# A change to a kernel

A Trainium2 kernel in Tile for eight cores. Each change is traced through the code before it is run; then its result is given, and at the end why.

## The inputs

From the reference program:

~~~python
kernel_name = 'mk_xattn_ffn_d1_seqx_r8_928edb'
~~~

The reference program's inputs, by name, type and shape, before any split over the cores:

~~~text
x: bfloat16 [4, 256, 512]
ctx_4096: bfloat16 [4, 1601, 512]
L0_xattn_Wq: bfloat16 [512, 512]
L0_xattn_Wk: bfloat16 [512, 128]
L0_xattn_Wv: bfloat16 [512, 128]
L0_xattn_Wo: bfloat16 [512, 512]
L0_ffn_gate_w: bfloat16 [16, 512]
L0_ffn_u: bfloat16 [896, 512]
L0_ffn_g: bfloat16 [896, 512]
L0_ffn_d: bfloat16 [512, 896]
~~~

## The kernel

This version passes the check below.

~~~python
import numpy as np
import ml_dtypes
from contextlib import ExitStack
from concourse import mybir
BF = mybir.dt.bfloat16
F32 = mybir.dt.float32
I32 = mybir.dt.int32
ACT = mybir.ActivationFunctionType
ALU = mybir.AluOpType
AX = mybir.AxisListType
NK = 1601
NT = 13
NQ = 64
NCH = 2
def input_shard_spec():
    return {
        "x": (("core_a", "core_b"), "hbm", None),
        "ctx_4096": (("core_a", "core_b"), None, None),
    }
def kernel(tc, ins, outs):
    nc = tc.nc
    x = ins["x"][0]
    ctx = ins["ctx_4096"][0]
    Wq, Wk, Wv, Wo = (ins["L0_xattn_" + n] for n in ("Wq", "Wk", "Wv", "Wo"))
    gw, uw, gg, dw = (ins["L0_ffn_" + n] for n in ("gate_w", "u", "g", "d"))
    out = outs[0]
    mask_np = np.zeros((128, 8), np.float32)
    for g in range(8):
        mask_np[g * 16:(g + 1) * 16, g] = 0.25
    sel_np = np.zeros((16, 896), np.float32)
    for e in range(16):
        sel_np[e, e * 56:(e + 1) * 56] = 0.5
    mask_d = nc.inline_tensor(mask_np, name="c_mask")
    ident_d = nc.inline_tensor(np.eye(128, dtype=np.float32).astype(ml_dtypes.bfloat16), name="c_ident")
    sel_d = nc.inline_tensor(sel_np.astype(ml_dtypes.bfloat16), name="c_sel")
    with ExitStack() as es:
        cp = es.enter_context(tc.sbuf_pool(name="const", bufs=1))
        wp = es.enter_context(tc.sbuf_pool(name="work", bufs=2))
        ep = es.enter_context(tc.sbuf_pool(name="expp", bufs=3))
        ps = es.enter_context(tc.psum_pool(name="psc", bufs=2))
        pv = es.enter_context(tc.psum_pool(name="ppv", bufs=1))
        pm = es.enter_context(tc.psum_pool(name="pmi", bufs=1))
        x_s = cp.tile([128, 512], BF, name="x_s")
        x_r = cp.tile([64, NCH, 512], BF, name="x_r")
        ctxT = cp.tile([128, 4, 1664], BF, name="ctxT")
        wq_s = cp.tile([128, 4, 512], BF, name="wq_s")
        wk_s = cp.tile([128, 4, 128], BF, name="wk_s")
        wv_s = cp.tile([128, 4, 128], BF, name="wv_s")
        wo_s = cp.tile([128, 4, 512], BF, name="wo_s")
        gT = cp.tile([128, 4, 896], BF, name="gT")
        uT = cp.tile([128, 4, 896], BF, name="uT")
        dT = cp.tile([128, 7, 512], BF, name="dT")
        gwT = cp.tile([128, 4, 16], BF, name="gwT")
        mask = cp.tile([128, 8], F32, name="mask")
        ident = cp.tile([128, 128], BF, name="ident")
        sel = cp.tile([16, 896], BF, name="sel")
        kT = cp.tile([128, NT * 128], BF, name="kT")
        vx = cp.tile([128, NT, 8, 17], BF, name="vx")
        qz = cp.tile([128, NCH, 8, 4, NQ], BF, name="qz")
        nc.sync.dma_start(out=x_s[:], in_=x)
        nc.scalar.dma_start(out=wq_s[:], in_=Wq.rearrange("(c p) n -> p c n", p=128))
        nc.scalar.dma_start(out=wk_s[:], in_=Wk.rearrange("(c p) n -> p c n", p=128))
        nc.scalar.dma_start(out=wv_s[:], in_=Wv.rearrange("(c p) n -> p c n", p=128))
        nc.gpsimd.dma_start(out=ident[:], in_=ident_d[:, :])
        nc.gpsimd.dma_start(out=mask[:], in_=mask_d[:, :])
        for a, b in ((0, 512), (512, 1024), (1024, 1600)):
            nc.sync.dma_start_transpose(out=ctxT[:, :, a:b], in_=ctx[a:b, :])
        with nc.allow_non_contiguous_dma(reason="one key"):
            nc.gpsimd.dma_start(out=ctxT[:, :, 1600:1601], in_=ctx[1600:1601, :].rearrange("o (c p) -> p c o", p=128))
        nc.gpsimd.dma_start(out=x_r[:], in_=x.rearrange("(c q) n -> q c n", q=NQ))
        nc.gpsimd.dma_start(out=sel[:], in_=sel_d[:, :])
        for t in range(2):
            for r2 in range(2):
                nc.gpsimd.dma_start(
                    out=wo_s[:, t * 2 + r2, :],
                    in_=Wo[t * 256:(t + 1) * 256, :].rearrange("(a r d) n -> r a d n", r=2, d=16)[r2],
                )
        nc.sync.dma_start_transpose(out=gwT[:], in_=gw[:, :])
        nc.sync.dma_start_transpose(out=gT[:], in_=gg[:, :])
        nc.sync.dma_start_transpose(out=uT[:], in_=uw[:, :])
        nc.sync.dma_start_transpose(out=dT[:], in_=dw[:, :])
        nc.gpsimd.memset(vx[:], 1.0)
        nc.gpsimd.memset(vx[:, NT - 1], 0.0)
        nc.gpsimd.memset(vx[0:NK - (NT - 1) * 128, NT - 1, :, 16:17], 1.0)
        nc.gpsimd.memset(kT[:, NK:], 0.0)
        def layernorm(dst, src, p):
            st = wp.tile([p, 6], F32, name="ln_st")
            mv = wp.tile([p, 2], F32, name="ln_mv")
            y = wp.tile([p, 1], F32, name="ln_y")
            a = wp.tile([p, 1], F32, name="ln_a")
            v = wp.tile([p, 1], F32, name="ln_v")
            nc.vector.bn_stats(out=st[:], in_=src)
            nc.vector.bn_aggr(out=mv[:], in_=st[:])
            nc.vector.tensor_scalar(out=v[:], in0=mv[:, 1:2], scalar1=1e-5, scalar2=None, op0=ALU.add)
            nc.vector.tensor_scalar(out=y[:].bitcast(I32), in0=v[:].bitcast(I32), scalar1=1, scalar2=None,
                                    op0=ALU.logical_shift_right)
            nc.vector.tensor_scalar(out=y[:].bitcast(I32), in0=y[:].bitcast(I32), scalar1=-1.0,
                                    scalar2=float(0x5F3759DF), op0=ALU.mult, op1=ALU.add)
            for _ in range(3):
                nc.vector.scalar_tensor_tensor(out=a[:], in0=y[:], scalar=v[:], in1=y[:], op0=ALU.mult, op1=ALU.mult)
                nc.vector.tensor_scalar(out=a[:], in0=a[:], scalar1=-0.5, scalar2=1.5, op0=ALU.mult, op1=ALU.add)
                nc.vector.tensor_tensor(out=y[:], in0=y[:], in1=a[:], op=ALU.mult)
            nc.vector.tensor_scalar(out=dst, in0=src, scalar1=mv[:, 0:1], scalar2=y[:], op0=ALU.subtract, op1=ALU.mult)
        xn = cp.tile([128, 512], BF, name="xn")
        xnT = cp.tile([128, 4, 128], BF, name="xnT")
        layernorm(xn[:], x_s[:], 128)
        tp = ps.tile([128, 1536], F32, name="sc")
        tpb = tp[:, 0:256].bitcast(BF)
        for c in range(4):
            nc.tensor.transpose(tpb[:, c * 128:(c + 1) * 128], xn[:, c * 128:(c + 1) * 128], ident[:])
        nc.vector.tensor_copy(xnT[:].rearrange("p c q -> p (c q)"), tpb)
        wqp = cp.tile([128, 4, 4, 8, 16], BF, name="wqp")
        for c in range(4):
            src = wq_s[:, c, :].rearrange("p (g r d) -> p r g d", g=8, r=4)
            (nc.scalar.copy if c < 2 else nc.gpsimd.tensor_copy)(wqp[:, c], src)
        qp = pm.tile([128, 4, 128], F32, name="misc")
        for r in range(4):
            for c in range(4):
                lhs = wqp[:, c, r].rearrange("p g d -> p (g d)")
                nc.tensor.matmul(qp[:, r, :], lhs, xnT[:, c, :], start=(r == 0 and c == 0), stop=(c == 3),
                                 skip_group_check=True)
        for ch in range(NCH):
            for g in range(8):
                nc.vector.tensor_scalar(out=qz[:, ch, g], in0=qp[:, :, ch * NQ:(ch + 1) * NQ],
                                        scalar1=mask[:, g:g + 1], scalar2=None, op0=ALU.mult)
        for a, b in ((0, 512), (512, 1024), (1024, 1536), (1536, NK)):
            kp = ps.tile([128, 1536], F32, name="sc")
            for c in range(4):
                nc.tensor.matmul(kp[:, 0:b - a], wk_s[:, c, :], ctxT[:, c, a:b], start=(c == 0), stop=(c == 3))
            nc.scalar.copy(kT[:, a:b], kp[:, 0:b - a])
            for t in range(a // 128, (b + 127) // 128):
                n = min(128, NK - t * 128)
                o = 512 + (t - a // 128) * 128
                for c in range(4):
                    nc.tensor.matmul(kp[0:n, o:o + 128], ctxT[:, c, t * 128:t * 128 + n], wv_s[:, c, :],
                                     start=(t == a // 128 and c == 0), stop=(c == 3), skip_group_check=True)
            n = min(128, b - a)
            m = (b - a + 127) // 128
            nc.vector.tensor_copy(
                vx[0:n, a // 128:a // 128 + m, :, 0:16],
                kp[0:n, 512:512 + m * 128].rearrange("p (t g d) -> p t g d", t=m, g=8))
        evers = []
        for ch in range(NCH):
            acc = pv.tile([128, 8, 2, 17], F32, name="acc")
            banks = [(t, s) for t in range(NT) for s in range(4)]
            first = True
            for i in range(0, len(banks), 3):
                grp = banks[i:i + 3]
                sc = ps.tile([128, 1536], F32, name="sc")
                for k, (t, s) in enumerate(grp):
                    nc.tensor.matmul(sc[:, k * 512:(k + 1) * 512], kT[:, t * 128:(t + 1) * 128],
                                     qz[:, ch, 2 * s:2 * s + 2].rearrange("p g r q -> p (g r q)"),
                                     start=True, stop=True)
                ex = ep.tile([128, 1536], BF, name="ex")
                w = len(grp) * 512
                nc.scalar.activation(ex[:, 0:w], sc[:, 0:w], ACT.Exp)
                for k, (t, s) in enumerate(grp):
                    for j in range(2):
                        for rr in range(2):
                            o = k * 512 + j * 256 + rr * 128
                            nc.tensor.matmul(acc[:, 2 * s + j, rr, :], ex[:, o:o + 128], vx[:, t, 2 * s + j, :],
                                             start=first, stop=(t == NT - 1), skip_group_check=True)
                            first = False
            rd = wp.tile([128, 8, 2, 1], F32, name="rd")
            at = wp.tile([128, 8, 2, 16], BF, name="at")
            nc.vector.reciprocal(rd[:], acc[:, :, :, 16:17])
            nc.vector.tensor_tensor(out=at[:], in0=acc[:, :, :, 0:16], in1=rd[:].to_broadcast([128, 8, 2, 16]),
                                    op=ALU.mult)
            aT = wp.tile([128, 2, 128], BF, name="aT")
            tp = pm.tile([128, 512], F32, name="misc")
            tpb = tp[:, 0:128].bitcast(BF)
            for t in range(2):
                nc.tensor.transpose(tpb[:, t * 128:(t + 1) * 128],
                                    at[:, t * 4:(t + 1) * 4].rearrange("p g r d -> p (g r d)"), ident[:])
            nc.vector.tensor_copy(aT[:].rearrange("p t q -> p (t q)"), tpb)
            op = pm.tile([64, 512], F32, name="misc")
            for k in range(4):
                t, r2 = k // 2, k % 2
                nc.tensor.matmul(op[:], aT[:, t, r2 * 64:(r2 + 1) * 64], wo_s[:, k, :], start=(k == 0), stop=(k == 3))
            x1 = wp.tile([64, 512], F32, name="x1")
            nc.vector.tensor_tensor(out=x1[:], in0=op[:], in1=x_r[:, ch, :], op=ALU.add)
            x2f = wp.tile([64, 512], F32, name="x2f")
            x2 = wp.tile([64, 512], BF, name="x2")
            x2l = wp.tile([64, 512], BF, name="x2l")
            layernorm(x2f[:], x1[:], 64)
            nc.vector.tensor_copy(x2[:], x2f[:])
            nc.vector.tensor_tensor(out=x2l[:], in0=x2f[:], in1=x2[:], op=ALU.subtract)
            x2T = wp.tile([128, 4, 64], BF, name="x2T")
            tp = pm.tile([128, 512], F32, name="misc")
            tpb = tp[:, 0:128].bitcast(BF)
            for c in range(4):
                nc.tensor.transpose(tpb[:, c * 64:(c + 1) * 64], x2[:, c * 128:(c + 1) * 128], ident[0:64, 0:64])
            nc.vector.tensor_copy(x2T[:].rearrange("p c q -> p (c q)"), tpb)
            x2lT = wp.tile([128, 4, 64], BF, name="x2lT")
            tp = pm.tile([128, 512], F32, name="misc")
            tpb = tp[:, 0:128].bitcast(BF)
            for c in range(4):
                nc.tensor.transpose(tpb[:, c * 64:(c + 1) * 64], x2l[:, c * 128:(c + 1) * 128], ident[0:64, 0:64])
            nc.vector.tensor_copy(x2lT[:].rearrange("p c q -> p (c q)"), tpb)
            lp = pm.tile([128, 512], F32, name="misc")
            for c in range(4):
                nc.tensor.matmul(lp[0:64, 0:16], x2T[:, c, :], gwT[:, c, :], start=(c == 0), stop=False)
            for c in range(4):
                nc.tensor.matmul(lp[0:64, 0:16], x2lT[:, c, :], gwT[:, c, :], start=False, stop=(c == 3))
            lg = wp.tile([64, 16], F32, name="lg")
            nc.vector.tensor_copy(lg[:], lp[0:64, 0:16])
            m8 = wp.tile([64, 8], F32, name="m8")
            nc.vector.max(out=m8[:], in_=lg[:])
            sel2 = wp.tile([64, 16], F32, name="sel2")
            nc.vector.tensor_scalar(out=sel2[:], in0=lg[:], scalar1=m8[:, 1:2], scalar2=None, op0=ALU.is_ge)
            nc.vector.tensor_scalar(out=lg[:], in0=lg[:], scalar1=m8[:, 0:1], scalar2=None, op0=ALU.subtract)
            ee = wp.tile([64, 16], F32, name="ee")
            nc.scalar.activation(ee[:], lg[:], ACT.Exp)
            ws = wp.tile([64, 1], F32, name="ws")
            nc.vector.tensor_tensor(out=ee[:], in0=ee[:], in1=sel2[:], op=ALU.mult)
            nc.vector.reduce_sum(out=ws[:], in_=ee[:], axis=AX.X)
            nc.vector.reciprocal(ws[:], ws[:])
            wb = wp.tile([64, 16], BF, name="wb")
            nc.vector.tensor_scalar(out=wb[:], in0=ee[:], scalar1=ws[:], scalar2=None, op0=ALU.mult)
            wtp = pm.tile([128, 512], F32, name="misc")
            nc.tensor.transpose(wtp[0:16, 0:32].bitcast(BF), wb[:], ident[0:64, 0:64])
            wT = wp.tile([16, 64], BF, name="wT")
            nc.vector.tensor_copy(wT[:], wtp[0:16, 0:32].bitcast(BF))
            wbp = pm.tile([128, 512], F32, name="misc")
            for m in range(7):
                nc.tensor.matmul(wbp[:, m * 64:(m + 1) * 64], sel[:, m * 128:(m + 1) * 128], wT[:],
                                 start=(m == 0), stop=True, skip_group_check=True)
            wB = wp.tile([128, 448], F32, name="wB")
            nc.vector.tensor_copy(wB[:], wbp[:, 0:448])
            hT = wp.tile([128, 7, 64], BF, name="hT")
            for m0, m1 in ((0, 4), (4, 7)):
                gp = pm.tile([128, 512], F32, name="misc")
                nm = m1 - m0
                fst = True
                for k, wt in enumerate((gT, uT)):
                    for m in range(m0, m1):
                        o = k * 256 + (m - m0) * 64
                        for c in range(4):
                            nc.tensor.matmul(gp[:, o:o + 64], wt[:, c, m * 128:(m + 1) * 128], x2T[:, c, :],
                                             start=fst, stop=(c == 3), skip_group_check=True)
                            fst = False
                n = nm * 64
                th = wp.tile([128, 256], F32, name="th")
                nc.scalar.activation(th[:, 0:n], gp[:, 0:n], ACT.Tanh, scale=0.5)
                nc.vector.scalar_tensor_tensor(out=th[:, 0:n], in0=th[:, 0:n], scalar=1.0, in1=gp[:, 0:n],
                                               op0=ALU.add, op1=ALU.mult)
                nc.vector.tensor_tensor(out=th[:, 0:n], in0=th[:, 0:n], in1=gp[:, 256:256 + n], op=ALU.mult)
                nc.vector.tensor_tensor(out=hT[:, m0:m1].rearrange("p m q -> p (m q)"), in0=th[:, 0:n],
                                        in1=wB[:, m0 * 64:m1 * 64], op=ALU.mult)
            dp = pm.tile([64, 512], F32, name="misc")
            for m in range(7):
                nc.tensor.matmul(dp[:], hT[:, m, :], dT[:, m, :], start=(m == 0), stop=(m == 6))
            res = cp.tile([64, 512], BF, name=f"res{ch}")
            nc.vector.tensor_tensor(out=res[:], in0=dp[:], in1=x1[:], op=ALU.add)
            every = cp.tile([64, 8, 512], BF, name=f"every{ch}")
            with tc.collective(replica_groups=[list(range(8))], shared_outs=[every[:]], sems=1) as cc:
                (recv,) = cc.sems
                inc = cc.remote_dma_broadcast_einops(every[:], res[:], remote_sem=recv, repeat="R p f -> S p R f")
                cc.wait_inc(recv, inc, acquire=[every[:]])
            nc.sync.dma_start(
                out=out.rearrange("b (h c q) n -> c q (b h) n", h=2, c=NCH)[ch], in_=every[:])
~~~

## The check

Each version is built for the chip and then run in the instruction-level simulator with its race detector on. The run must end, and the outputs must be finite and agree with the reference within bounds. A version can fail by a data race, a semaphore race, a deadlock, NaN or inf, wrong values, a read of memory that it has not written, or a refusal by the build. The simulator fills memory that was never written with NaN and refuses most reads of bytes that still belong to an earlier tile. Tile gives a tile its slot at its first write; tiles of one tag take their slots in the order in which the code first writes them, while other ready work may be reordered; a deadlock over slots is found when the kernel is built.

## Change 1, to the kernel above

~~~diff
--- before.py
+++ after.py
@@ -32,6 +32,7 @@
         sel_np[e, e * 56:(e + 1) * 56] = 0.5
     mask_d = nc.inline_tensor(mask_np, name="c_mask")
     ident_d = nc.inline_tensor(np.eye(128, dtype=np.float32).astype(ml_dtypes.bfloat16), name="c_ident")
+    identf_d = nc.inline_tensor(np.eye(64, dtype=np.float32), name="c_identf")
     sel_d = nc.inline_tensor(sel_np.astype(ml_dtypes.bfloat16), name="c_sel")
     with ExitStack() as es:
         cp = es.enter_context(tc.sbuf_pool(name="const", bufs=1))
@@ -44,6 +45,7 @@
         x_r = cp.tile([64, NCH, 512], BF, name="x_r")
         ctxT = cp.tile([128, 4, 1664], BF, name="ctxT")
         wq_s = cp.tile([128, 4, 512], BF, name="wq_s")
+        wqp = cp.tile([128, 4, 4, 8, 16], BF, name="wqp")
         wk_s = cp.tile([128, 4, 128], BF, name="wk_s")
         wv_s = cp.tile([128, 4, 128], BF, name="wv_s")
         wo_s = cp.tile([128, 4, 512], BF, name="wo_s")
@@ -53,22 +55,28 @@
         gwT = cp.tile([128, 4, 16], BF, name="gwT")
         mask = cp.tile([128, 8], F32, name="mask")
         ident = cp.tile([128, 128], BF, name="ident")
+        identf = cp.tile([64, 64], F32, name="identf")
         sel = cp.tile([16, 896], BF, name="sel")
         kT = cp.tile([128, NT * 128], BF, name="kT")
         vx = cp.tile([128, NT, 8, 17], BF, name="vx")
         qz = cp.tile([128, NCH, 8, 4, NQ], BF, name="qz")
+        xn = cp.tile([128, 512], BF, name="xn")
+        xnT = cp.tile([128, 4, 128], BF, name="xnT")
+        CUT = ((0, 384), (384, 768), (768, 1152), (1152, 1600))
         nc.sync.dma_start(out=x_s[:], in_=x)
+        nc.scalar.dma_start(out=wk_s[:], in_=Wk.rearrange("(c p) n -> p c n", p=128))
         nc.scalar.dma_start(out=wq_s[:], in_=Wq.rearrange("(c p) n -> p c n", p=128))
-        nc.scalar.dma_start(out=wk_s[:], in_=Wk.rearrange("(c p) n -> p c n", p=128))
         nc.scalar.dma_start(out=wv_s[:], in_=Wv.rearrange("(c p) n -> p c n", p=128))
+        nc.scalar.preload_act_table(ACT.Exp)
         nc.gpsimd.dma_start(out=ident[:], in_=ident_d[:, :])
         nc.gpsimd.dma_start(out=mask[:], in_=mask_d[:, :])
-        for a, b in ((0, 512), (512, 1024), (1024, 1600)):
+        for a, b in CUT:
             nc.sync.dma_start_transpose(out=ctxT[:, :, a:b], in_=ctx[a:b, :])
         with nc.allow_non_contiguous_dma(reason="one key"):
             nc.gpsimd.dma_start(out=ctxT[:, :, 1600:1601], in_=ctx[1600:1601, :].rearrange("o (c p) -> p c o", p=128))
         nc.gpsimd.dma_start(out=x_r[:], in_=x.rearrange("(c q) n -> q c n", q=NQ))
         nc.gpsimd.dma_start(out=sel[:], in_=sel_d[:, :])
+        nc.gpsimd.dma_start(out=identf[:], in_=identf_d[:, :])
         for t in range(2):
             for r2 in range(2):
                 nc.gpsimd.dma_start(
@@ -83,6 +91,7 @@
         nc.gpsimd.memset(vx[:, NT - 1], 0.0)
         nc.gpsimd.memset(vx[0:NK - (NT - 1) * 128, NT - 1, :, 16:17], 1.0)
         nc.gpsimd.memset(kT[:, NK:], 0.0)
+        es.enter_context(tc.manual_schedule(engines={mybir.EngineType.PE, mybir.EngineType.Activation, mybir.EngineType.DVE}))
         def layernorm(dst, src, p):
             st = wp.tile([p, 6], F32, name="ln_st")
             mv = wp.tile([p, 2], F32, name="ln_mv")
@@ -91,171 +100,296 @@
             v = wp.tile([p, 1], F32, name="ln_v")
             nc.vector.bn_stats(out=st[:], in_=src)
             nc.vector.bn_aggr(out=mv[:], in_=st[:])
-            nc.vector.tensor_scalar(out=v[:], in0=mv[:, 1:2], scalar1=1e-5, scalar2=None, op0=ALU.add)
-            nc.vector.tensor_scalar(out=y[:].bitcast(I32), in0=v[:].bitcast(I32), scalar1=1, scalar2=None,
-                                    op0=ALU.logical_shift_right)
-            nc.vector.tensor_scalar(out=y[:].bitcast(I32), in0=y[:].bitcast(I32), scalar1=-1.0,
-                                    scalar2=float(0x5F3759DF), op0=ALU.mult, op1=ALU.add)
-            for _ in range(3):
+            nc.vector.tensor_scalar(out=v[:], in0=mv[:, 1:2], scalar1=1e-5, scalar2=0.5, op0=ALU.add, op1=ALU.mult)
+            nc.vector.tensor_scalar(out=y[:].bitcast(I32), in0=v[:].bitcast(I32), scalar1=-0.5,
+                                    scalar2=float(0x5F3759DF - (1 << 22)), op0=ALU.mult, op1=ALU.add)
+            for _ in range(2):
                 nc.vector.scalar_tensor_tensor(out=a[:], in0=y[:], scalar=v[:], in1=y[:], op0=ALU.mult, op1=ALU.mult)
-                nc.vector.tensor_scalar(out=a[:], in0=a[:], scalar1=-0.5, scalar2=1.5, op0=ALU.mult, op1=ALU.add)
-                nc.vector.tensor_tensor(out=y[:], in0=y[:], in1=a[:], op=ALU.mult)
+                nc.vector.scalar_tensor_tensor(out=y[:], in0=a[:], scalar=1.5, in1=y[:], op0=ALU.subtract, op1=ALU.mult)
             nc.vector.tensor_scalar(out=dst, in0=src, scalar1=mv[:, 0:1], scalar2=y[:], op0=ALU.subtract, op1=ALU.mult)
-        xn = cp.tile([128, 512], BF, name="xn")
-        xnT = cp.tile([128, 4, 128], BF, name="xnT")
+        def qproj(ch, q0):
+            qp = pm.tile([128, 512], F32, name="misc")[:, 0:4 * NQ].rearrange("p (r q) -> p r q", r=4)
+            for r in range(4):
+                for c in range(4):
+                    nc.tensor.matmul(qp[:, r, :], wqp[:, c, r].rearrange("p g d -> p (g d)"), xnT[:, c, q0:q0 + NQ],
+                                     start=(r == 0 and c == 0), stop=(c == 3), skip_group_check=True)
+            return qp
+        def qmask(ch, qp, g, eng):
+            if eng == "a":
+                nc.scalar.mul(qz[:, ch, g], qp, mask[:, g:g + 1])
+            else:
+                nc.vector.tensor_scalar(out=qz[:, ch, g], in0=qp, scalar1=mask[:, g:g + 1], scalar2=None, op0=ALU.mult)
+        def kproj(pool, name, a, b, eng):
+            kp = pool.tile([128, 512], F32, name=name)
+            for c in range(4):
+                nc.tensor.matmul(kp[:, 0:b - a], wk_s[:, c, :], ctxT[:, c, a:b], start=(c == 0), stop=(c == 3))
+            eng(kT[:, a:b], kp[:, 0:b - a])
+        def vproj(pool, name, t0, t1):
+            vp = pool.tile([128, 512], F32, name=name)
+            n = min(128, NK - t0 * 128)
+            for t in range(t0, t1):
+                o = (t - t0) * 128
+                for c in range(4):
+                    nc.tensor.matmul(vp[0:n, o:o + 128], ctxT[:, c, t * 128:t * 128 + n], wv_s[:, c, :],
+                                     start=(t == t0 and c == 0), stop=(c == 3), skip_group_check=True)
+            nc.vector.tensor_copy(vx[0:n, t0:t1, :, 0:16],
+                                  vp[0:n, 0:(t1 - t0) * 128].rearrange("p (t g d) -> p t g d", t=t1 - t0, g=8))
         layernorm(xn[:], x_s[:], 128)
+        for c in range(4):
+            src = wq_s[:, c, :].rearrange("p (g r d) -> p r g d", g=8, r=4)
+            (nc.scalar.copy if c < 2 else nc.gpsimd.tensor_copy)(wqp[:, c], src)
+        kproj(pv, "acc", 0, 384, nc.scalar.copy)
         tp = ps.tile([128, 1536], F32, name="sc")
         tpb = tp[:, 0:256].bitcast(BF)
         for c in range(4):
             nc.tensor.transpose(tpb[:, c * 128:(c + 1) * 128], xn[:, c * 128:(c + 1) * 128], ident[:])
         nc.vector.tensor_copy(xnT[:].rearrange("p c q -> p (c q)"), tpb)
-        wqp = cp.tile([128, 4, 4, 8, 16], BF, name="wqp")
-        for c in range(4):
-            src = wq_s[:, c, :].rearrange("p (g r d) -> p r g d", g=8, r=4)
-            (nc.scalar.copy if c < 2 else nc.gpsimd.tensor_copy)(wqp[:, c], src)
-        qp = pm.tile([128, 4, 128], F32, name="misc")
-        for r in range(4):
-            for c in range(4):
-                lhs = wqp[:, c, r].rearrange("p g d -> p (g d)")
-                nc.tensor.matmul(qp[:, r, :], lhs, xnT[:, c, :], start=(r == 0 and c == 0), stop=(c == 3),
-                                 skip_group_check=True)
-        for ch in range(NCH):
+        qp0 = qproj(0, 0)
+        for g in range(8):
+            qmask(0, qp0, g, "a" if g == 1 else "v")
+        vproj(pv, "acc", 0, 3)
+        def bg0():
+            for i in range(1, 4):
+                a, b = i * 384, (i + 1) * 384
+                kproj(pm, "misc", a, b, nc.vector.tensor_copy)
+                yield
+                vproj(pm, "misc", i * 3, i * 3 + 3)
+                yield
+            kproj(pm, "misc", 1536, NK, nc.vector.tensor_copy)
+            vproj(pm, "misc", 12, 13)
+            yield
+            qp = qproj(1, NQ)
             for g in range(8):
-                nc.vector.tensor_scalar(out=qz[:, ch, g], in0=qp[:, :, ch * NQ:(ch + 1) * NQ],
-                                        scalar1=mask[:, g:g + 1], scalar2=None, op0=ALU.mult)
-        for a, b in ((0, 512), (512, 1024), (1024, 1536), (1536, NK)):
-            kp = ps.tile([128, 1536], F32, name="sc")
-            for c in range(4):
-                nc.tensor.matmul(kp[:, 0:b - a], wk_s[:, c, :], ctxT[:, c, a:b], start=(c == 0), stop=(c == 3))
-            nc.scalar.copy(kT[:, a:b], kp[:, 0:b - a])
-            for t in range(a // 128, (b + 127) // 128):
-                n = min(128, NK - t * 128)
-                o = 512 + (t - a // 128) * 128
-                for c in range(4):
-                    nc.tensor.matmul(kp[0:n, o:o + 128], ctxT[:, c, t * 128:t * 128 + n], wv_s[:, c, :],
-                                     start=(t == a // 128 and c == 0), stop=(c == 3), skip_group_check=True)
-            n = min(128, b - a)
-            m = (b - a + 127) // 128
-            nc.vector.tensor_copy(
-                vx[0:n, a // 128:a // 128 + m, :, 0:16],
-                kp[0:n, 512:512 + m * 128].rearrange("p (t g d) -> p t g d", t=m, g=8))
-        evers = []
-        for ch in range(NCH):
-            acc = pv.tile([128, 8, 2, 17], F32, name="acc")
-            banks = [(t, s) for t in range(NT) for s in range(4)]
-            first = True
-            for i in range(0, len(banks), 3):
-                grp = banks[i:i + 3]
-                sc = ps.tile([128, 1536], F32, name="sc")
-                for k, (t, s) in enumerate(grp):
-                    nc.tensor.matmul(sc[:, k * 512:(k + 1) * 512], kT[:, t * 128:(t + 1) * 128],
-                                     qz[:, ch, 2 * s:2 * s + 2].rearrange("p g r q -> p (g r q)"),
-                                     start=True, stop=True)
-                ex = ep.tile([128, 1536], BF, name="ex")
-                w = len(grp) * 512
-                nc.scalar.activation(ex[:, 0:w], sc[:, 0:w], ACT.Exp)
-                for k, (t, s) in enumerate(grp):
-                    for j in range(2):
-                        for rr in range(2):
-                            o = k * 512 + j * 256 + rr * 128
-                            nc.tensor.matmul(acc[:, 2 * s + j, rr, :], ex[:, o:o + 128], vx[:, t, 2 * s + j, :],
-                                             start=first, stop=(t == NT - 1), skip_group_check=True)
-                            first = False
+                qmask(1, qp, g, "v")
+            yield
+        def tail(ch, acc, final):
+            nbank = [0]
+            cur = [None]
+            def bank():
+                if not final:
+                    return pm.tile([128, 512], F32, name="misc")
+                if nbank[0] >= 6:
+                    nbank[0] += 1
+                    return (pv if nbank[0] == 7 else pm).tile([128, 512], F32, name="acc" if nbank[0] == 7 else "misc")
+                if nbank[0] % 3 == 0:
+                    cur[0] = ps.tile([128, 1536], F32, name="sc")
+                b = cur[0][:, (nbank[0] % 3) * 512:(nbank[0] % 3 + 1) * 512]
+                nbank[0] += 1
+                return b
+            copy2 = nc.scalar.copy if final else nc.vector.tensor_copy
             rd = wp.tile([128, 8, 2, 1], F32, name="rd")
             at = wp.tile([128, 8, 2, 16], BF, name="at")
-            nc.vector.reciprocal(rd[:], acc[:, :, :, 16:17])
-            nc.vector.tensor_tensor(out=at[:], in0=acc[:, :, :, 0:16], in1=rd[:].to_broadcast([128, 8, 2, 16]),
+            accv = acc[:, 0:272].rearrange("p (g r d) -> p g r d", g=8, r=2)
+            nc.vector.reciprocal(rd[:], accv[:, :, :, 16:17])
+            nc.vector.tensor_tensor(out=at[:], in0=accv[:, :, :, 0:16], in1=rd[:].to_broadcast([128, 8, 2, 16]),
                                     op=ALU.mult)
+            if final:
+                xp = bank()
+                nc.tensor.matmul(xp[0:64, :], ident[0:64, 0:64], x_r[:, ch, :], start=True, stop=False,
+                                 skip_group_check=True)
+            yield
+            yield
             aT = wp.tile([128, 2, 128], BF, name="aT")
-            tp = pm.tile([128, 512], F32, name="misc")
+            tp = bank()
             tpb = tp[:, 0:128].bitcast(BF)
             for t in range(2):
                 nc.tensor.transpose(tpb[:, t * 128:(t + 1) * 128],
                                     at[:, t * 4:(t + 1) * 4].rearrange("p g r d -> p (g r d)"), ident[:])
-            nc.vector.tensor_copy(aT[:].rearrange("p t q -> p (t q)"), tpb)
-            op = pm.tile([64, 512], F32, name="misc")
+                copy2(aT[:, t], tpb[:, t * 128:(t + 1) * 128])
+            yield
+            yield
+            if not final:
+                xp = bank()
             for k in range(4):
                 t, r2 = k // 2, k % 2
-                nc.tensor.matmul(op[:], aT[:, t, r2 * 64:(r2 + 1) * 64], wo_s[:, k, :], start=(k == 0), stop=(k == 3))
-            x1 = wp.tile([64, 512], F32, name="x1")
-            nc.vector.tensor_tensor(out=x1[:], in0=op[:], in1=x_r[:, ch, :], op=ALU.add)
+                nc.tensor.matmul(xp[0:64, :], aT[:, t, r2 * 64:(r2 + 1) * 64], wo_s[:, k, :],
+                                 start=(k == 0 and not final), stop=(k == 3), skip_group_check=True)
+            if final:
+                x1 = xp[0:64, :]
+            else:
+                x1t = wp.tile([64, 512], F32, name="x1")
+                nc.vector.tensor_tensor(out=x1t[:], in0=xp[0:64, :], in1=x_r[:, ch, :], op=ALU.add)
+                x1 = x1t[:]
             x2f = wp.tile([64, 512], F32, name="x2f")
-            x2 = wp.tile([64, 512], BF, name="x2")
-            x2l = wp.tile([64, 512], BF, name="x2l")
-            layernorm(x2f[:], x1[:], 64)
-            nc.vector.tensor_copy(x2[:], x2f[:])
-            nc.vector.tensor_tensor(out=x2l[:], in0=x2f[:], in1=x2[:], op=ALU.subtract)
+            layernorm(x2f[:], x1, 64)
+            if final:
+                ob = bank()
+                for h in range(2):
+                    nc.tensor.matmul(ob[h * 64:h * 64 + 64, 0:256], ident[0:64, 0:64],
+                                     x_r[:, ch, h * 256:(h + 1) * 256], start=True, stop=False, skip_group_check=True)
+                for k in range(4):
+                    t, r2 = k // 2, k % 2
+                    for h in range(2):
+                        nc.tensor.matmul(ob[h * 64:h * 64 + 64, 0:256], aT[:, t, r2 * 64:(r2 + 1) * 64],
+                                         wo_s[:, k, h * 256:(h + 1) * 256], start=False, stop=False,
+                                         skip_group_check=True)
+            for _ in range(4):
+                yield
             x2T = wp.tile([128, 4, 64], BF, name="x2T")
-            tp = pm.tile([128, 512], F32, name="misc")
-            tpb = tp[:, 0:128].bitcast(BF)
+            x2lT = wp.tile([128, 4, 64], BF, name="x2lT")
+            tp = bank()
             for c in range(4):
-                nc.tensor.transpose(tpb[:, c * 64:(c + 1) * 64], x2[:, c * 128:(c + 1) * 128], ident[0:64, 0:64])
-            nc.vector.tensor_copy(x2T[:].rearrange("p c q -> p (c q)"), tpb)
-            x2lT = wp.tile([128, 4, 64], BF, name="x2lT")
-            tp = pm.tile([128, 512], F32, name="misc")
-            tpb = tp[:, 0:128].bitcast(BF)
-            for c in range(4):
-                nc.tensor.transpose(tpb[:, c * 64:(c + 1) * 64], x2l[:, c * 128:(c + 1) * 128], ident[0:64, 0:64])
-            nc.vector.tensor_copy(x2lT[:].rearrange("p c q -> p (c q)"), tpb)
-            lp = pm.tile([128, 512], F32, name="misc")
-            for c in range(4):
-                nc.tensor.matmul(lp[0:64, 0:16], x2T[:, c, :], gwT[:, c, :], start=(c == 0), stop=False)
-            for c in range(4):
-                nc.tensor.matmul(lp[0:64, 0:16], x2lT[:, c, :], gwT[:, c, :], start=False, stop=(c == 3))
-            lg = wp.tile([64, 16], F32, name="lg")
-            nc.vector.tensor_copy(lg[:], lp[0:64, 0:16])
+                nc.tensor.transpose(tp[:, c * 64:(c + 1) * 64], x2f[:, c * 128:(c + 1) * 128], identf[:])
+            v2, v2l = (w[:].rearrange("p c q -> p (c q)") for w in (x2T, x2lT))
+            copy2(v2, tp[:, 0:256])
+            nc.vector.tensor_tensor(out=v2l, in0=tp[:, 0:256], in1=v2, op=ALU.subtract)
+            yield
+            yield
+            lp = bank()
+            for j, w in enumerate((x2T, x2lT)):
+                for c in range(4):
+                    nc.tensor.matmul(lp[0:64, 0:16], w[:, c, :], gwT[:, c, :], start=(j == 0 and c == 0),
+                                     stop=(j == 1 and c == 3), skip_group_check=True)
+            lg = lp[0:64, 0:16]
             m8 = wp.tile([64, 8], F32, name="m8")
-            nc.vector.max(out=m8[:], in_=lg[:])
-            sel2 = wp.tile([64, 16], F32, name="sel2")
-            nc.vector.tensor_scalar(out=sel2[:], in0=lg[:], scalar1=m8[:, 1:2], scalar2=None, op0=ALU.is_ge)
-            nc.vector.tensor_scalar(out=lg[:], in0=lg[:], scalar1=m8[:, 0:1], scalar2=None, op0=ALU.subtract)
+            nm = wp.tile([64, 1], F32, name="nm")
             ee = wp.tile([64, 16], F32, name="ee")
-            nc.scalar.activation(ee[:], lg[:], ACT.Exp)
+            em = wp.tile([64, 16], F32, name="em")
             ws = wp.tile([64, 1], F32, name="ws")
-            nc.vector.tensor_tensor(out=ee[:], in0=ee[:], in1=sel2[:], op=ALU.mult)
-            nc.vector.reduce_sum(out=ws[:], in_=ee[:], axis=AX.X)
+            wb = wp.tile([64, 16], BF, name="wb")
+            nc.vector.max(out=m8[:], in_=lg)
+            nc.vector.tensor_scalar(out=nm[:], in0=m8[:, 0:1], scalar1=-1.0, scalar2=None, op0=ALU.mult)
+            nc.scalar.activation(ee[:], lg, ACT.Exp, bias=nm[:])
+            nc.vector.scalar_tensor_tensor(out=em[:], in0=lg, scalar=m8[:, 1:2], in1=ee[:], op0=ALU.is_ge,
+                                           op1=ALU.mult, accum_out=ws[:])
             nc.vector.reciprocal(ws[:], ws[:])
-            wb = wp.tile([64, 16], BF, name="wb")
-            nc.vector.tensor_scalar(out=wb[:], in0=ee[:], scalar1=ws[:], scalar2=None, op0=ALU.mult)
-            wtp = pm.tile([128, 512], F32, name="misc")
-            nc.tensor.transpose(wtp[0:16, 0:32].bitcast(BF), wb[:], ident[0:64, 0:64])
-            wT = wp.tile([16, 64], BF, name="wT")
-            nc.vector.tensor_copy(wT[:], wtp[0:16, 0:32].bitcast(BF))
-            wbp = pm.tile([128, 512], F32, name="misc")
-            for m in range(7):
-                nc.tensor.matmul(wbp[:, m * 64:(m + 1) * 64], sel[:, m * 128:(m + 1) * 128], wT[:],
-                                 start=(m == 0), stop=True, skip_group_check=True)
-            wB = wp.tile([128, 448], F32, name="wB")
-            nc.vector.tensor_copy(wB[:], wbp[:, 0:448])
+            nc.vector.tensor_scalar(out=wb[:], in0=em[:], scalar1=ws[:], scalar2=None, op0=ALU.mult)
+            yield
+            yield
+            def gu(b, o, wt, m0, m1, fst):
+                for m in range(m0, m1):
+                    for c in range(4):
+                        nc.tensor.matmul(b[:, o + (m - m0) * 64:o + (m - m0 + 1) * 64], wt[:, c, m * 128:(m + 1) * 128],
+                                         x2T[:, c, :], start=fst, stop=(c == 3), skip_group_check=True)
+                        fst = False
+            def gatew():
+                wtp = bank() if not final else lp
+                wtb = wtp[0:16, 64:96].bitcast(BF)
+                nc.tensor.transpose(wtb, wb[:], ident[0:64, 0:64])
+                wT = wp.tile([16, 64], BF, name="wT")
+                copy2(wT[:], wtb)
+                return wT
+            def gateb(wT):
+                wbp = bank()
+                for m in range(7):
+                    nc.tensor.matmul(wbp[:, m * 64:(m + 1) * 64], sel[:, m * 128:(m + 1) * 128], wT[:],
+                                     start=(m == 0), stop=True, skip_group_check=True)
+                wB = wp.tile([128, 448], BF, name="wB")
+                copy2(wB[:], wbp[:, 0:448])
+                return wB
             hT = wp.tile([128, 7, 64], BF, name="hT")
-            for m0, m1 in ((0, 4), (4, 7)):
-                gp = pm.tile([128, 512], F32, name="misc")
-                nm = m1 - m0
-                fst = True
-                for k, wt in enumerate((gT, uT)):
+            if final:
+                halves = ((0, 4), (4, 7))
+                gb = []
+                for m0, m1 in halves:
+                    b = bank()
+                    gu(b, 0, gT, m0, m1, True)
+                    gu(b, 256, uT, m0, m1, False)
+                    gb.append((b, b))
+                    if m0 == 0:
+                        wT = gatew()
+                wB = gateb(wT)
+            else:
+                wT = gatew()
+                yield
+                wB = gateb(wT)
+                yield
+                halves = ((0, 2), (2, 4), (4, 6), (6, 7))
+                gb = [None] * 4
+            dp = None
+            for i, (m0, m1) in enumerate(halves):
+                n = (m1 - m0) * 64
+                if final:
+                    g_, u_ = gb[i][0][:, 0:n], gb[i][1][:, 256:256 + n]
+                else:
+                    b = bank()
+                    gu(b, 0, gT, m0, m1, True)
+                    yield
+                    gu(b, 256, uT, m0, m1, False)
+                    g_, u_ = b[:, 0:n], b[:, 256:256 + n]
+                th = wp.tile([128, 256], F32, name="th")
+                uw_ = wp.tile([128, 256], F32, name="uw")
+                nc.scalar.activation(th[:, 0:n], g_, ACT.Tanh, scale=0.5)
+                nc.vector.tensor_tensor(out=uw_[:, 0:n], in0=u_, in1=wB[:, m0 * 64:m1 * 64], op=ALU.mult)
+                nc.vector.scalar_tensor_tensor(out=th[:, 0:n], in0=th[:, 0:n], scalar=1.0, in1=g_,
+                                               op0=ALU.add, op1=ALU.mult)
+                nc.vector.tensor_tensor(out=hT[:, m0:m1].rearrange("p m q -> p (m q)"), in0=th[:, 0:n],
+                                        in1=uw_[:, 0:n], op=ALU.mult)
+                if final:
                     for m in range(m0, m1):
-                        o = k * 256 + (m - m0) * 64
-                        for c in range(4):
-                            nc.tensor.matmul(gp[:, o:o + 64], wt[:, c, m * 128:(m + 1) * 128], x2T[:, c, :],
-                                             start=fst, stop=(c == 3), skip_group_check=True)
-                            fst = False
-                n = nm * 64
-                th = wp.tile([128, 256], F32, name="th")
-                nc.scalar.activation(th[:, 0:n], gp[:, 0:n], ACT.Tanh, scale=0.5)
-                nc.vector.scalar_tensor_tensor(out=th[:, 0:n], in0=th[:, 0:n], scalar=1.0, in1=gp[:, 0:n],
-                                               op0=ALU.add, op1=ALU.mult)
-                nc.vector.tensor_tensor(out=th[:, 0:n], in0=th[:, 0:n], in1=gp[:, 256:256 + n], op=ALU.mult)
-                nc.vector.tensor_tensor(out=hT[:, m0:m1].rearrange("p m q -> p (m q)"), in0=th[:, 0:n],
-                                        in1=wB[:, m0 * 64:m1 * 64], op=ALU.mult)
-            dp = pm.tile([64, 512], F32, name="misc")
-            for m in range(7):
-                nc.tensor.matmul(dp[:], hT[:, m, :], dT[:, m, :], start=(m == 0), stop=(m == 6))
-            res = cp.tile([64, 512], BF, name=f"res{ch}")
-            nc.vector.tensor_tensor(out=res[:], in0=dp[:], in1=x1[:], op=ALU.add)
-            every = cp.tile([64, 8, 512], BF, name=f"every{ch}")
+                        for h in range(2):
+                            nc.tensor.matmul(ob[h * 64:h * 64 + 64, 0:256], hT[:, m, :],
+                                             dT[:, m, h * 256:(h + 1) * 256], start=False, stop=(m == 6),
+                                             skip_group_check=True)
+                else:
+                    yield
+                    yield
+            if not final:
+                dp = bank()
+                for m in range(7):
+                    nc.tensor.matmul(dp[0:64, :], hT[:, m, :], dT[:, m, :], start=(m == 0), stop=(m == 6))
+                    if m % 2 == 1:
+                        yield
+                res = cp.tile([64, 512], BF, name="res0")
+                nc.vector.tensor_tensor(out=res[:], in0=dp[0:64, :], in1=x1, op=ALU.add)
+                yield
+            else:
+                res = cp.tile([128, 256], BF, name="res1")
+                nc.vector.tensor_copy(res[:, 0:128], ob[:, 0:128])
+                nc.scalar.copy(res[:, 128:256], ob[:, 128:256])
+            P, F = (128, 256) if final else (64, 512)
+            every = cp.tile([P, 8, F], BF, name=f"every{ch}")
             with tc.collective(replica_groups=[list(range(8))], shared_outs=[every[:]], sems=1) as cc:
                 (recv,) = cc.sems
                 inc = cc.remote_dma_broadcast_einops(every[:], res[:], remote_sem=recv, repeat="R p f -> S p R f")
                 cc.wait_inc(recv, inc, acquire=[every[:]])
-            nc.sync.dma_start(
-                out=out.rearrange("b (h c q) n -> c q (b h) n", h=2, c=NCH)[ch], in_=every[:])
+            ov = out.rearrange("b (h c q) n -> c q (b h) n", h=2, c=NCH)[ch]
+            if final:
+                nc.sync.dma_start(out=ov[:, :, 0:256], in_=every[0:64])
+                nc.scalar.dma_start(out=ov[:, :, 256:512], in_=every[64:128])
+            else:
+                nc.sync.dma_start(out=ov, in_=every[:])
+            yield
+        banks = []
+        for ch in range(NCH):
+            for T in range(4):
+                banks += [(ch, 3 * T + j, s) for s in range(4) for j in range(3)]
+            banks += [(ch, 12, s) for s in range(4)]
+        groups = [banks[i:i + 3] for i in range(0, len(banks), 3)]
+        def scores(grp):
+            sc = ps.tile([128, 1536], F32, name="sc")
+            for k, (ch, t, s) in enumerate(grp):
+                nc.tensor.matmul(sc[:, k * 512:(k + 1) * 512], kT[:, t * 128:(t + 1) * 128],
+                                 qz[:, ch, 2 * s:2 * s + 2].rearrange("p g r q -> p (g r q)"), start=True, stop=True)
+            return sc
+        bg = bg0()
+        pend = [scores(groups[0]), scores(groups[1])]
+        accs = [None, None]
+        for i, grp in enumerate(groups):
+            sc = pend.pop(0)
+            w = len(grp) * 512
+            ex = ep.tile([128, 1536], BF, name="ex")
+            nc.scalar.activation(ex[:, 0:w], sc[:, 0:w], ACT.Exp)
+            if i + 2 < len(groups):
+                pend.append(scores(groups[i + 2]))
+            for k, (ch, t, s) in enumerate(grp):
+                first = accs[ch] is None
+                if first:
+                    accs[ch] = pv.tile([128, 512], F32, name="acc")
+                for j in range(2):
+                    for rr in range(2):
+                        o = k * 512 + j * 256 + rr * 128
+                        a = ((2 * s + j) * 2 + rr) * 17
+                        nc.tensor.matmul(accs[ch][:, a:a + 17], ex[:, o:o + 128], vx[:, t, 2 * s + j, :],
+                                         start=first, stop=(t == NT - 1), skip_group_check=True)
+                        first = False
+                if ch == 0 and t == 12 and s == 3:
+                    for _ in bg:
+                        pass
+                    bg = tail(0, accs[0], False)
+                    next(bg)
+            next(bg, None)
+        for _ in bg:
+            pass
+        for _ in tail(1, accs[1], True):
+            pass
~~~

### Trace

1. Hunks in order.
 - `identf_d`/`identf`: fp32 64x64 identity, loaded on gpsimd.
 - `wqp`, `xn`, `xnT` are allocated earlier, in `cp`.
 - `CUT` has four context ranges, the wk load moves ahead of wq, and an Exp table preload is added.
 - `manual_schedule` covers PE, Activation and DVE.
 - `layernorm` gets a halved v, one fused seed and two Newton trips.
 - `qproj`, `qmask`, `kproj` and `vproj` are helpers on tags "misc" and "acc". `bg0` and `tail` are generators interleaved with the score groups.
 - The tail has PSUM residual sums, an fp32 transpose, fused gate weights and a bf16 `wB`. The final half uses `ob` with two column halves and `res1` [128,256].
 - The final output leaves in two DMAs.

2. `CUT`: (0,384), (384,768), (768,1152), (1152,1600) gives 384, 384, 384 and 448 rows, all multiples of 16. Destination starts are 768, 1536 and 2304 bytes, all multiples of 32. Column 1600 still comes from the gpsimd DMA. All transposes are on sync, so there is one transposing stream.

3. `layernorm`. With v = X/2, bits(X) = bits(v) + 2^23, so half of it adds 2^22. The constant `0x5F3759DF - (1 << 22)` with -0.5*bits(v) is the same seed. Does the sign survive? `(a - 1.5) * y` flips it each trip. Trip 1 gives a negative y, trip 2 has a = y*v*y positive and flips y back. Two trips end positive. Error goes from about 3e-2 to about 2e-3 to about 5e-6. This is a common factor per row, so it does not reorder the gate logits.

4. PSUM space: "sc" is 2 slots of 3 banks = 6, "acc" 1 and "misc" 1, in all 8 banks. It fits exactly.

5. Are keys and values ready when used? `next(bg, None)` closes each trip; `scores(groups[i+2])` comes before it. T=0 is groups 0-3, T=1 is 4-7, T=2 is 8-11, T=3 is 12-15, and t=12 is group 16 plus the first bank of 17.
 - Scores of group 4 are written in trip 2. The kproj of 384:768 ran at the end of trip 0, vproj 3-5 at the end of trip 1.
 - Scores of group 8 are in trip 6; kproj 768:1152 ran in trip 2.
 - Scores of group 12 are in trip 10; kproj ran in trip 4.
 - Group 16 is in trip 14; the t=12 step ran in trip 6. Group 17 needs `qz` of ch 1 in trip 15; the `qproj(1, NQ)` step ran in trip 7.
 Every read follows its writer. `kT[:, NK:]` and the zero rows of `vx` come from the earlier gpsimd memsets.

6. Can the fixed order lock a slot?
 - "sc": the initial `tp` is freed by the copy to `xnT`. Groups 0 and 1 are pending. In trip i the Exp read of slot i precedes scores i+2, which reuses it.
 - "acc": kproj, then its copy; vproj, then its copy; then `accs[0]`. Bank index 51 is (0,12,3), k=0 of group 17. There `bg` is drained, and `next(bg)` emits `reciprocal` and `tensor_tensor`, the only readers of `accs[0]`. Only then does k=1 write `accs[1]`.
 - "misc" in `bg0`: each tile is read by its vector copies before the next is written.
 - "misc" in `tail(0)`: tp, copy; xp, add into `x1t`; tp, copy and subtract; lp, last read by `scalar_tensor_tensor`; wtp, copy; wbp, copy; four b tiles, each last read by the `th` product; dp, read by `res`. No tile is touched after its successor's first write.

7. Final `bank()`: xp 0, tp 1, ob 2 in one sc tile; x2f transpose 3, lp 4, first b 5 in the second. The seventh call has `nbank` 6, becomes 7 and takes "acc", whose `accs[1]` readers were emitted at the top of the tail. The eighth, `wbp`, takes "misc", free since `res0`. `gatew` reuses `lp`. There are eight calls and eight banks, with no ninth.

8. Written bits in xp: the identity matmul with `start=True` sets x_r, and the aT matmuls have `start` False because `k == 0 and not final` is false. The transpose between them goes to another bank, so its clearing does not touch xp. x1 = x + attention output holds.

9. Written bits in ob: h=0 starts on partitions 0-63, h=1 on 64-127. The Trainium skill's PSUM page says a start clears the bank only in the quadrants written. The second start therefore leaves h=0 alone. The aT and hT products add with `start=False`, and nothing else is written to that bank. The row tile starts at 0 throughout, and column tiles are 0 and 64. The operands start at partition 0, so the placement is legal.

10. `lp` reuse: `wtb = lp[0:16, 64:96]` holds 64 bf16. The transpose clears the bank's bits but not its data, and no further matmul adds to `lp`. Logit reads precede it through `wb`. Aligned pairs with an even count are correct.

11. Bank collisions: `res[:, 0:128]` on DVE and `res[:, 128:256]` on ACT read one bank, as do Tanh and the `uw_` product. Different engines on the same bank of one tensor are serialized by the framework. `xp` is in bank 0 and `ob` in bank 2 of their tile: different banks.

12. Operands. `tensor_tensor(v2l, tp, v2)` and the gate `scalar_tensor_tensor` each have one PSUM input. The fp32 transpose has fp32 data, identity and output. `nc.scalar.mul` takes a [128,1] fp32 scale. No gpsimd operand is in PSUM.

13. Gate: ee = exp(lg - max), em = (lg >= second) * ee. Does `accum_out=ws` sum, or fold with op1 = mult? A product would be zero for masked entries and `reciprocal` would give inf. The printed lines do not say, and the Trainium skill does not say for this call; it describes DVE's accumulator as serving fused reduction. A sum is the reading the code needs. This stays open as a small risk.

14. Tanh identity: (1+tanh(g/2))*g*u*0.5w, with 0.5 in `sel`. The product is regrouped but equal; bf16 `wB` adds about 0.4% at most, ahead of a bf16 hT.

15. Output: `res1` partition 64h+q holds columns 256h to 256h+255. `every[0:64]` goes to columns 0:256 and `every[64:128]` to 256:512, which matches. `res1`, `every1` and the collective's semaphore are separate from the first half's. `wait_inc` acquires `every` before both DMAs.

16. Weighing: no ordering, slot or bit fault was found. The riskiest new access is the `ob` accumulation with two starts in one bank, closed by the `h * 64` output ranges in disjoint quadrants. For slots, `next(bg)` before `accs[1]` closes the "acc" chain. The leftover doubt is the `accum_out` reduction and unseen builder calls. The forecast is a pass.

Verdict before the run: it passes the check (chance of passing: 80 in 100).

### Result

The version passed the check.

## Why change 1 passed

A near version deadlocked:

~~~text
concourse.bass_interp.DeadlockException: Deadlock detected!
Tile sc_1238 (needed by I-1239, InstMatmult from kernel.py::259) is waiting for a slot of tag 'sc' (without tag= or offset=, a tile's tag is its name) of pool 'psc' (bufs=2); all of that tag's slots are held by sc_1137, sc_1175.
If the tiles on a line above must be live at the same time, raise bufs= for their tag or give some of them another tag.
Core 0, ins I-1240, InstMatmult from kernel.py::259 deadlocked waiting for instruction I-1239, InstMatmult from kernel.py::259 to start in instruction I-1240
[cut]
~~~

From that version to this one:

~~~diff
--- before.py
+++ after.py
@@ -169,4 +169,7 @@
                 if not final:
                     return pm.tile([128, 512], F32, name="misc")
+                if nbank[0] >= 6:
+                    nbank[0] += 1
+                    return (pv if nbank[0] == 7 else pm).tile([128, 512], F32, name="acc" if nbank[0] == 7 else "misc")
                 if nbank[0] % 3 == 0:
                     cur[0] = ps.tile([128, 1536], F32, name="sc")
~~~

The easiest place to break was PSUM slots in `tail(1, accs[1], True)`. It calls `bank()` eight times: xp, aT transpose, ob, x2f transpose, lp, first b, second b, wbp. The first six fill two "sc" tiles, three banks each.

Neither tile is free at the seventh call. The first holds `ob`, which takes the `hT` matmuls and is read by the `res1` copies. The second holds the first b, read by Tanh and the vector products. All of these are written later in the code than `gu(b, 0, gT, m0, m1, True)` for the second half. The `hT` matmuls stand behind that `gu` on PE, which is under `manual_schedule`. The vector product of the first b waits for `wB`, whose `gateb` matmuls also stand behind it there.

The near version lacked `if nbank[0] >= 6:`, so call seven asked for a third "sc" tile. Its message matches: `sc_1238`, needed by matmul I-1239, waits while `sc_1137` and `sc_1175` hold both slots. Counted from the hunk header, `kernel.py::259` is the matmul inside `gu` in that version, and only call seven first writes an "sc" tile there. So I-1239 is the second half's first `gu` matmul, and the holders are the tail's two tiles.

In this version call seven takes "acc", whose readers `reciprocal` and `tensor_tensor` open the same tail. Call eight takes "misc", last read by the `res0` addition. Neither release depends on later PE work. The slot count comes from the code (`bufs=2`, `bufs=1`) and the wait from the message.

On a chip. No chip run of this version is shown, and a pass in the simulator leaves that open.

The trace in hindsight. The forecast was right. Step 7 decided it, with the count of eight calls over eight banks and the readers that free "acc" and "misc". It left unsaid why the two "sc" tiles stay held: later `ob` matmuls and b reads.

Step 14's bound, "bf16 `wB` adds about 0.4% at most", holds but is loose. Each column of `sel` has one nonzero entry, 0.5, and `wT` is already bf16, so every product is a bf16 value and the cast adds 0 (barring underflow).

The pass settles step 13's doubt for the simulator: `accum_out=ws` behaves as a sum there, as the values agree with the reference. It also settles that the build accepts the helper calls. Step 13 had rested on a guess about that accumulator.

To carry over. When a tail under a manual schedule takes several PSUM banks from one multi-bank tile, count its allocations and find each tile's last access; a further tile of that tag must not be first written while all of that tag's slots are held by tiles whose release needs accesses that come later on the same engine.
